# A change to a kernel

A Trainium2 kernel in raw Bass. Each change is traced through the code before it is run; then its result is given, and at the end why.

## The inputs

From the reference program:

~~~python
kernel_name = 'mk_conv_preact_d1_conv_nchw768_r2_e411df'
_drawn_inputs = setup_inputs
def setup_inputs(seed: int=0):
    np.random.seed(seed)
    _w = jnp.asarray
    def _rec_inputs():
        import jax
        import jax.numpy as jnp
        _gk = jax.random.key(seed)
        x = -0.0002221 + 1 * jax.random.normal(jax.random.fold_in(_gk, 1), (32, 384, 32, 32), jnp.float32)
        return x
    x = _rec_inputs()
    def _L0_conv_setup():
        import jax, jax.numpy as jnp
        import numpy as np
        DIM = 384
        HEADS = 12
        B, C, H, W = (32, DIM, 32, 32)
        key = jax.random.key(seed)
        k1, k2, k3, k4 = jax.random.split(key, 4)
        x = jax.random.normal(k1, (B, C, H, W), dtype=jnp.float32)
        scale = 1.0 / np.sqrt(DIM)
        qkv_w = jax.random.normal(k2, (DIM, DIM), dtype=jnp.float32) * scale
        temp = jnp.ones((HEADS, 1), dtype=jnp.float32)
        out_w = jax.random.normal(k3, (DIM, DIM), dtype=jnp.float32) * scale
        out_b = jax.random.normal(k4, (DIM,), dtype=jnp.float32) * 0.01
        return {'x': x, 'qkv_w': qkv_w, 'temp': temp, 'out_w': out_w, 'out_b': out_b}
    _L0_conv_all = _L0_conv_setup()
    _L0_conv_in = {k: v for k, v in _L0_conv_all.items() if k in ('qkv_w', 'temp', 'out_w', 'out_b')}
    del _L0_conv_all
    return {'x': x, 'L0_conv_qkv_w': _L0_conv_in['qkv_w'], 'L0_conv_temp': _L0_conv_in['temp'], 'L0_conv_out_w': _L0_conv_in['out_w'], 'L0_conv_out_b': _L0_conv_in['out_b']}
def setup_inputs(seed=0):
    import zlib
    import numpy as np
    out = dict(_drawn_inputs(seed))
    spreads = {'L0_conv_temp': (1.0, 0.6)}
    factors = {'L0_conv_out_b': 6.263}
    for name, (base, spread) in spreads.items():
        noise = np.random.default_rng([zlib.crc32(name.encode()), seed]).standard_normal(out[name].shape)
        drawn = base * np.exp(spread * noise) if base else spread * noise
        out[name] = jnp.asarray(drawn.astype(out[name].dtype))
    for name, factor in factors.items():
        out[name] = (out[name] * factor).astype(out[name].dtype)
    return out
~~~

## The kernel

This version passes the check below. Parts that the changes do not touch are left out, as marked.

~~~python
from contextlib import ExitStack
import concourse.bass as bass
from concourse import mybir
ALU = mybir.AluOpType
ACT = mybir.ActivationFunctionType
F32 = mybir.dt.float32
F32R = mybir.dt.float32r
AX_X = mybir.AxisListType.X
P = 128
GROUPS = 32
GN_EPS = 1e-5
NORM_FLOOR = 1e-12
SUM_FLOOR = 1e-8
SLOTS = 4
BANK = 512
QUAD = 32
(GN_MEASURED, GN_AGGREGATED, GN_LOGGED, GN_SEEDED, GN_SCALED, GN_RESIDUE, GN_ROOTED, GN_STEPS) = range(1, 9)
MM_AGGREGATED, MM_MEANS, MM_OFFSET, MM_SPREAD, MM_VARIANCES = range(1, 6)
BY_MATMUL = 3
HEADSUM_STEPS = 3
IDLE_TURNS = (6, 4, 8, 15)
SM_SHIFTED, SM_STEPS = 3, 8
ATTENDED = 3 + 4
U_STEPS = ATTENDED + 3
TILE_STEPS = 5
class Image:
    def __init__(self, number, slot):
        self.number, self.slot = number, slot % SLOTS
    def __add__(self, n):
        return Image(self.number + n, self.slot + n)
    def __sub__(self, n):
        return self + -n
    def follows(self, n):
        return not isinstance(self.number, int) or self.number >= n
    def counts(self, each, more=0):
        return self.number * each + more
    def of(self, dram):
        known = isinstance(self.number, int)
        return dram[self.number] if known else dram[bass.ds(self.number, 1)].squeeze(0)
FIRST = Image(0, 0)
def conv_attention(nc, x, qkv_w, temp, out_w, out_b, y):
    B, C, H, W = x.shape
    N = H * W
    HEADS = temp.shape[0]
    D = C // HEADS
    T = C // P
    HPT = P // D
    HALVES = N // BANK
    BLOCKS = N // P
    QUADS = P // QUAD
    PER_GROUP = C // GROUPS // T
# ... lines 52 to 54 left out
    with ExitStack() as ctx:
        def sb(name, shape, dt=F32):
            return ctx.enter_context(nc.sbuf_tensor(name, shape, dt))
        def pb(name, shape):
            return ctx.enter_context(nc.psum_tensor(name, shape, F32))
        def sem(name):
            return ctx.enter_context(nc.semaphore(name))
        X = sb("X", [P, SLOTS, T * N])
        XN = sb("XN", [P, T, N])
        XH = sb("XH", [P, T, N], F32R)
        XL = sb("XL", [P, T, N], F32R)
        WV = sb("WV", [P, 2, T, N])
        WS = sb("WS", [P, 2, T, N])
        UH = sb("UH", [P, T, N], F32R)
        UL = sb("UL", [P, T, N], F32R)
# ... lines 70 to 73 left out
        identity = sb("identity", [P, P])
        head_mask = sb("head_mask", [P, T, QUAD])
        ones = sb("ones", [P, P])
# ... lines 77 to 79 left out
        bias = sb("bias", [P, T])
# ... lines 81 to 93 left out
        residue = sb("residue", [P, 1])
        norm = sb("norm", [P, 2, 2])
        sumsq = sb("sumsq", [P, T])
        inv = sb("inv", [P, 2, T])
        headsum = sb("headsum", [P, T, QUAD])
        smax = sb("smax", [P, BLOCKS])
        SE = sb("SE", [P, BLOCKS, HEADS])
        ssum = sb("ssum", [P, BLOCKS])
        srec = sb("srec", [P, BLOCKS])
        PIT = sb("PIT", [P, T, QUAD + 1])
        PIB = sb("PIB", [P, T, BLOCKS * QUADS, QUAD + 1])
        pick = sb("pick", [P, T, HEADS])
        pi_tot = sb("pi_tot", [P, T])
        dots = sb("dots", [P, 4, T])
        stats_dram = nc.dram_tensor("stats_rows", [P, T * HALVES * 6], F32).ap()
        pi_dram = nc.dram_tensor("pi", [HEADS, BLOCKS * QUADS * (QUAD + 1)], F32).ap()
        acc = pb("acc", [P, T, N])
        scores = pb("scores", [P, BANK])
        ST = scores[:, N // QUADS:2 * N // QUADS].rearrange("p (b h) -> p b h", h=QUAD)
        EX = scores[:, 0:BLOCKS * HEADS].rearrange("p (b h) -> p b h", h=HEADS)
        PI = scores[:, P:P + HEADS * BLOCKS].rearrange("p (h b) -> p h b", h=HEADS)
        small = pb("small", [P, BANK])
        temp_ps = scores[:, C:C + HEADS]
        first_loaded = [sem(f"first_loaded_{t}") for t in range(T)]
        x_loaded = sem("x_loaded")
        y_stored = sem("y_stored")
        w1_loaded = sem("w1_loaded")
        w2_loaded = sem("w2_loaded")
        consts_loaded = sem("consts_loaded")
        masks_step = sem("masks_step")
        w2_mixed = sem("w2_mixed")
# ... lines 125 to 141 left out
        xl_done = sem("xl_done")
        m1_done = sem("m1_done")
        squared = sem("squared")
        w_kept = sem("w_kept")
        headsum_step = sem("headsum_step")
        scores_done = sem("scores_done")
        sm_step = sem("sm_step")
        exp_done = sem("exp_done")
        pi_written = [sem(f"pi_written_{t}") for t in range(T)]
        pi_spread = [sem(f"pi_spread_{t}") for t in range(T)]
        u_step = sem("u_step")
        tile_step = sem("tile_step")
        uh_done = sem("uh_done")
        ul_done = [sem(f"ul_done_{t}") for t in range(T)]
        m2_done = sem("m2_done")
        y_done = sem("y_done")
        def turned(k):
            if k in (T, T + 1):
                return (scores, small)[k - T][:, 0:C]
            bank = k if k < T else T * HALVES - 1
            return acc[:, bank // HALVES, (bank % HALVES) * BANK:(bank % HALVES) * BANK + C]
        raw_w1 = WV[:, 0].rearrange("p t n -> p (t n)")[:, 0:T * C].rearrange("p (t c) -> p t c", t=T)
        raw_w2 = WS[:, 0].rearrange("p t n -> p (t n)")[:, 0:T * C]
        minus_w2 = WV[:, 1].rearrange("p t n -> p (t n)")[:, 0:T * C].rearrange("p (t c) -> p t c", t=T)
        mixed_w2 = WS[:, 1].rearrange("p t n -> p (t n)")[:, 0:T * C]
        def has(j):
            return not isinstance(j.number, int) or 0 <= j.number < B
        def by_tiles(j):
            return not j.follows(1) or has(j) and not has(j + 1)
        def tile_steps(j, t, steps):
            return (T * TILE_STEPS if j.follows(1) else 0) + TILE_STEPS * t + steps
        def scale_of(t):
            return dots[:, 3, t:t + 1]
        def wait_weighed(eng, j, t):
            if by_tiles(j):
                eng.wait_ge(tile_step, tile_steps(j, t, TILE_STEPS))
            else:
                eng.wait_ge(u_step, j.counts(U_STEPS, ATTENDED + t + 1))
        def in_blocks(tile):
            return tile.rearrange("p (b n) -> p b n", n=QUAD)
        def norm_of(j):
            return norm[:, j.slot % 2, 0:1], norm[:, j.slot % 2, 1:2]
        def w_tile(j, t):
            return WV[:, j.slot % 2, t, :]
        def square_tile(j, t):
            return WS[:, j.slot % 2, t, :]
        def x_tile(j, t):
            return X[:, j.slot, t * N:(t + 1) * N]
        def write_stats(eng, j):
            if has(j):
                eng.wait_ge(gn_step, j.counts(GN_STEPS, GN_MEASURED))
                if j.follows(BY_MATMUL + 1):
                    eng.wait_ge(stats_gathered, j.counts(16, -16 * BY_MATMUL))
                eng.dma_start(stats_dram, stats[:].rearrange("p k s -> p (k s)")).then_inc(stats_written, 16)
        def gather_stats(eng, j):
            if has(j):
                eng.wait_ge(gn_step, j.counts(GN_STEPS, GN_AGGREGATED - GN_STEPS))
                eng.wait_ge(stats_written, j.counts(16, 16 - 16 * BY_MATMUL))
                rows = stats_dram.rearrange("(g k) s -> g (k s)", k=PER_GROUP).unsqueeze(1)
                eng.dma_start(gathered[:], rows.to_broadcast([GROUPS, PER_GROUP, PER_GROUP * T * HALVES * 6]))\
                        .then_inc(stats_gathered, 16)
        def pipeline(eng, step, first, last):
            loop_first, loop_end = 2, B - 2
            assert (loop_end - loop_first) % SLOTS == 0
            for i in range(first, loop_first):
                step(Image(i, i))
            with eng.Fori(loop_first, loop_end - SLOTS + 1, SLOTS) as i:
                for k in range(SLOTS):
                    step(Image(i + k, loop_first + k))
            for i in range(loop_end, last + 1):
                step(Image(i, i))
        block = ctx.enter_context(nc.Block())
        @block.sync
        def _(sp):
            def load(j):
                if has(j):
                    if j.follows(2):
                        sp.wait_ge(x_loaded, j.counts(16, -16))
                    sp.dma_start(X[:, j.slot, :], j.of(x_img)).then_inc(x_loaded, 16)
            for t in range(T):
                sp.dma_start(x_tile(FIRST, t), FIRST.of(x_img)[:, t * N:(t + 1) * N]).then_inc(first_loaded[t], 16)
            sp.dma_start(raw_w1, qkv_w.rearrange("(t p) c -> p t c", t=T)).then_inc(w1_loaded, 16)
            sp.dma_start(raw_w2, out_w.rearrange("(p t) o -> p (t o)", t=T)).then_inc(w2_loaded, 16)
            for j in range(1, SLOTS):
                load(Image(j, j))
            def store(j):
                if has(j):
                    sp.wait_ge(y_done, j.counts(T, T))
                    sp.dma_start(j.of(y_img), X[:, j.slot, :]).then_inc(y_stored, 16)
            def store_part(j, begin, end, finished):
                sp.wait_ge(y_done, j.counts(T, finished))
                columns = slice(begin, end)
                sp.dma_start(j.of(y_img)[:, columns], X[:, j.slot, columns]).then_inc(y_stored, 16)
            def spread_pi(j):
                if has(j):
                    sp.wait_ge(sm_step, j.counts(SM_STEPS, SM_STEPS))
                    for t in range(T):
                        rows = pi_dram[t * HPT:(t + 1) * HPT].rearrange("h (b q n) -> q (h b) n", b=BLOCKS, q=QUADS)
                        sp.dma_start(rows, PIT[:, t, :]).then_inc(pi_written[t], 16)
                    for t in range(T):
                        sp.wait_ge(pi_written[t], j.counts(16, 16))
                        heads = pi_dram[t * HPT:(t + 1) * HPT].unsqueeze(0)\
                            .to_broadcast([D, HPT, BLOCKS * QUADS * (QUAD + 1)])
                        sp.dma_start(PIB[:, t].rearrange("p b n -> p (b n)"), heads).then_inc(pi_spread[t], 16)
            def step(i):
                if not i.follows(2):
                    spread_pi(i)
                    return
                store(i - 2)
                if has(i - 2) and has(i + 2):
                    sp.wait_ge(y_stored, (i - 2).counts(16, 16))
                    load(i + 2)
                spread_pi(i)
            step(FIRST)
            step(FIRST + 1)
            write_stats(sp, FIRST + BY_MATMUL)
            gather_stats(sp, FIRST + BY_MATMUL)
            pipeline(sp, step, 2, B)
            last = Image(B - 1, B - 1)
            for t in range(T - 1):
                store_part(last, t * N, (t + 1) * N, t + 1)
            for h in range(HALVES):
                store_part(last, (T - 1) * N + h * BANK, (T - 1) * N + (h + 1) * BANK, T + h)
            sp.wait_ge(y_stored, (B - 1 + T - 1 + HALVES) * 16)
        @block.gpsimd
        def _(pool):
            pool.memset(identity[:], 0.0).then_inc(masks_step, 1)
            pool.memset(head_mask[:], 0.0).then_inc(masks_step, 1)
            pool.wait_ge(masks_step, 2)
            pool.affine_select(out=identity[:], in_=identity[:], compare_op=ALU.not_equal, fill=1.0, base=0,
                               pattern=[[-1, P]], channel_multiplier=1).then_inc(masks_step, 1)
            pool.wait_ge(w2_loaded, 16)
            pool.tensor_copy(mixed_w2.rearrange("p (m d h) -> p m d h", d=D, h=HPT),
                             raw_w2.rearrange("p (m h d) -> p m d h", d=D, h=HPT)).then_inc(w2_mixed, 1)
            def x_lo(j, t):
                if has(j) and j.follows(1):
                    pool.wait_ge(xn_done, j.counts(T, t + 1))
                    pool.wait_ge(xh_done, j.counts(T, t + 1))
                    pool.wait_ge(m1_done, j.counts(T))
                    pool.tensor_tensor(XL[:, t, :], XN[:, t, :], XH[:, t, :].bitcast(F32),
                                       ALU.subtract).then_inc(xl_done, 1)
            def step(i):
                for t in range(T):
                    x_lo(i + 1, t)
            pool.wait_ge(xn_done, T)
            pool.wait_ge(xh_done, T)
            pool.wait_ge(xl_done, T - 1)
            pool.tensor_tensor(XL[:, T - 1, :], XN[:, T - 1, :], XH[:, T - 1, :].bitcast(F32),
                               ALU.subtract).then_inc(xl_done, 1)
            for k in range(T):
                pool.wait_ge(w2_copied, k + 1)
                pool.tensor_tensor(W2L[:, k, :], minus_w2[:, k, :], W2H[:, k, :].bitcast(F32),
                                   ALU.subtract).then_inc(w2_lo, 1)
            step(FIRST)
            pool.wait_ge(tile_step, tile_steps(FIRST, T - 1, TILE_STEPS))
            x_lo(FIRST + 2, 0)
            pool.wait_ge(ul_done[T - 1], 1)
            x_lo(FIRST + 2, 1)
            x_lo(FIRST + 2, 2)
            pipeline(pool, step, 2, B)
        @block.scalar
        def _(act):
            act.dma_start(temp_row[:], temp.rearrange("h a -> a h")).then_inc(consts_loaded, 16)
            act.dma_start(bias[:], out_b.rearrange("(p t) -> p t", t=T)).then_inc(consts_loaded, 16)
            def group_seeds(j):
                if has(j):
                    act.wait_ge(gn_step, j.counts(GN_STEPS, GN_AGGREGATED))
                    act.activation(log_var[:], group_mv[:, 1:2], ACT.Ln, bias=gn_eps[:]).then_inc(gn_step, 1)
                    act.wait_ge(gn_step, j.counts(GN_STEPS, GN_LOGGED))
                    act.activation(seed[:], log_var[:], ACT.Exp, scale=-0.5).then_inc(gn_step, 1)
# ... lines 312 to 314 left out
            def w1_higher():
                for k in range(T):
                    act.wait_ge(weights_turned, k + 1)
                    act.activation(W1H[:, k, :], turned(k), ACT.Copy).then_inc(weights_hi, 1)
            def w2_higher():
                for k in range(T):
                    act.wait_ge(weights_turned, T + k + 1)
                    act.activation(W2H[:, k, :], turned(T + k), ACT.Copy, scale=-1.0).then_inc(weights_hi, 1)
                    act.activation(minus_w2[:, k, :], turned(T + k), ACT.Copy, scale=-1.0).then_inc(w2_copied, 1)
            def u_hi(j, t):
                if has(j):
                    wait_weighed(act, j, t)
                    if j.follows(1):
                        act.wait_ge(m2_done, j.counts(T))
                        act.wait_ge(ul_done[t], j.counts(1))
                    act.activation(UH[:, t, :], w_tile(j, t), ACT.Copy).then_inc(uh_done, 1)
            def square_w(i, t):
                if has(i):
                    act.wait_ge(m1_done, i.counts(T, t + 1))
                    if i.follows(2):
                        act.wait_ge(u_step, i.counts(U_STEPS, t + 1 - 2 * U_STEPS))
                        act.wait_ge(scores_done, i.counts(1, -1))
                    if i.follows(1):
                        act.wait_ge(headsum_step, i.counts(HEADSUM_STEPS))
                    act.activation(square_tile(i, t), acc[:, t, :], ACT.Square,
                                   accum_out=sumsq[:, t:t + 1]).then_inc(squared, 1)
            def keep_w(i, t):
                if has(i):
                    act.wait_ge(m1_done, i.counts(T, t + 1))
                    if not i.follows(2) and i.follows(1):
                        act.wait_ge(w2_lo, T)
                    if i.follows(2):
                        act.wait_ge(uh_done, i.counts(T, t + 1 - 2 * T))
                        act.wait_ge(ul_done[t], i.counts(1, -1))
                    act.activation(w_tile(i, t), acc[:, t, :], ACT.Copy).then_inc(w_kept, 1)
            def normalise(j, t):
                if has(j):
                    rstd_j, shift_j = norm_of(j)
                    act.wait_ge(gn_step, j.counts(GN_STEPS, GN_STEPS))
                    act.wait_ge(xl_done, j.counts(T, t + 1 - T))
                    act.activation(XN[:, t, :], x_tile(j, t), ACT.Identity, bias=shift_j,
                                   scale=rstd_j).then_inc(xn_done, 1)
            def x_hi(j, t):
                if has(j):
                    rstd_j, shift_j = norm_of(j)
                    act.wait_ge(gn_step, j.counts(GN_STEPS, GN_STEPS))
                    if j.follows(1):
                        act.wait_ge(m1_done, j.counts(T))
                        act.wait_ge(xl_done, j.counts(T, t + 1 - T))
                    act.activation(XH[:, t, :], x_tile(j, t), ACT.Identity, bias=shift_j,
                                   scale=rstd_j).then_inc(xh_done, 1)
            def exponentials(i):
                if has(i):
                    act.wait_ge(sm_step, i.counts(SM_STEPS, SM_SHIFTED))
                    act.activation(EX, SE[:], ACT.Exp).then_inc(exp_done, 1)
            def step(i):
                square_w(i, 0)
                keep_w(i, 0)
                u_hi(i - 1, 0)
                square_w(i, 1)
                u_hi(i - 1, 1)
                u_hi(i - 1, 2)
                square_w(i, 2)
                if has(i):
                    group_seeds(i + 1)
                keep_w(i, 1)
                keep_w(i, 2)
                normalise(i + 1, 0)
                x_hi(i + 1, 0)
                exponentials(i)
                normalise(i + 1, 1)
                x_hi(i + 1, 1)
                normalise(i + 1, 2)
                x_hi(i + 1, 2)
                write_stats(act, i + 2)
                gather_stats(act, i + 2)
            def first_steps():
                zero, one, two = FIRST, FIRST + 1, FIRST + 2
                square_w(zero, 0)
                keep_w(zero, 0)
                group_seeds(one)
                square_w(zero, 1)
                square_w(zero, 2)
                keep_w(zero, 1)
                normalise(one, 0)
                keep_w(zero, 2)
                exponentials(zero)
                normalise(one, 1)
                normalise(one, 2)
                square_w(one, 0)
                group_seeds(two)
                keep_w(one, 0)
                square_w(one, 1)
                square_w(one, 2)
                keep_w(one, 1)
                normalise(two, 0)
                u_hi(zero, 0)
                keep_w(one, 2)
                x_hi(two, 0)
                u_hi(zero, 1)
                u_hi(zero, 2)
                exponentials(one)
                for t in range(1, T):
                    normalise(two, t)
                    x_hi(two, t)
            w1_higher()
            for t in range(T):
                x_hi(FIRST, t)
            w2_higher()
            first_steps()
            pipeline(act, step, 2, B)
        @block.tensor
        def _(pe):
            def turn_weights(ks):
                columns1 = raw_w1.rearrange("p o (c k) -> p k o c", k=T)
                columns2 = mixed_w2.rearrange("p (m o c) -> p o m c", m=T, o=T)
                for k in ks:
                    for m in range(T):
                        raw = columns1[:, k, m, :] if k < T else columns2[:, k - T, m, :]
                        if k < T:
                            into = turned(k)[:, m * P:(m + 1) * P].rearrange("p (d h) -> p h d", h=HPT)
                        else:
                            into = turned(k)[:, m * P:(m + 1) * P]
                        last = pe.transpose(into, raw, identity[:])
                    last.then_inc(weights_turned, 1)
            def idle_turns(into, count):
                for _ in range(count):
                    pe.matmul(into, ones[:], ones[:], start=True, stop=True)
            def group_means(j):
                pe.wait_ge(groups_set, 2)
                pe.wait_ge(mm_gn, j.counts(MM_VARIANCES, MM_AGGREGATED))
                pe.matmul(small[:, 0:1], group_mean[:], part_mv[:, 0:1], start=True, stop=True).then_inc(mm_gn, 1)
            def group_variances(j):
                pe.wait_ge(mm_gn, j.counts(MM_VARIANCES, MM_SPREAD))
                pe.matmul(small[:, 1:2], group_mean[:], spread[:], start=True, stop=True).then_inc(mm_gn, 1)
            def term(out, m, left, right, n, k):
                w, r = left[n == 1], right[n == 2]
# ... lines 452 to 464 left out
            def acc_left(j, t):
                pe.wait_ge(y_done, j.counts(T, t + 1))
            def first_product(i, t):
                def before(n, k):
                    if t == 0 and n == 0:
                        pe.wait_ge(xh_done, i.counts(T, k + 1))
                    if t == 0 and n == 2:
                        pe.wait_ge(xl_done, i.counts(T, k + 1))
                if has(i):
                    acc_left(i - 2, t)
                    product(acc[:, t, :], t, (W1H, W1L), (XH, XL), before, {}).then_inc(m1_done, 1)
            def second_product(j, t, inside):
                def before(n, k):
                    if t == 0 and n == 0:
                        pe.wait_ge(uh_done, j.counts(T, k + 1))
                    if t == 0 and n == 2:
                        pe.wait_ge(ul_done[k], j.counts(1, 1))
                pe.wait_ge(squared, (j + 1).counts(T, t + 1))
                pe.wait_ge(w_kept, (j + 1).counts(T, t + 1))
                product(acc[:, t, :], t, (W2H, W2L), (UH, UL), before, inside).then_inc(m2_done, 1)
            def opening_product(i, order, between):
                for t, ns in order:
                    if ns == (0, 1) and i.follows(1):
                        pe.wait_ge(squared, i.counts(T, t + 1 - T))
                        pe.wait_ge(w_kept, i.counts(T, t + 1 - T))
                    for k in range(T):
                        for n in ns:
                            if t == 0 and n == 0:
                                pe.wait_ge(xh_done, i.counts(T, k + 1))
                            if t == 0 and n == 2:
                                pe.wait_ge(xl_done, i.counts(T, k + 1))
                            last = term(acc[:, t, :], t, (W1H, W1L), (XH, XL), n, k)
                        if t == T - 1 and ns == (0, 1):
                            last.then_inc(xh_read, 1)
                        elif ns == (2,) and k == T - 1:
                            last.then_inc(m1_done, 1)
                        for other in between.get((t, ns, k), ()):
                            other()
            def product_by_k(j):
                for k in range(T):
                    pe.wait_ge(uh_done, j.counts(T, k + 1))
                    for t in range(T):
                        if k == 0 and j.follows(1):
                            acc_left(j - 1, t)
                        elif k == 0:
                            pe.wait_ge(squared, (j + 1).counts(T, t + 1))
                            pe.wait_ge(w_kept, (j + 1).counts(T, t + 1))
                        for n in (0, 1):
                            term(acc[:, t, :], t, (W2H, W2L), (UH, UL), n, k)
                for t in range(T):
                    for k in range(T):
                        if t == 0:
                            pe.wait_ge(ul_done[k], j.counts(1, 1))
                        last = term(acc[:, t, :], t, (W2H, W2L), (UH, UL), 2, k)
                    last.then_inc(m2_done, 1)
            def head_sums(i):
                if not has(i):
                    return
                pe.wait_ge(headsum_step, i.counts(HEADSUM_STEPS, HEADSUM_STEPS))
                pe.wait_ge(squared, i.counts(T, T))
                if i.follows(1):
                    pe.wait_ge(sm_step, i.counts(SM_STEPS))
                for t in range(T):
                    for q in range(QUADS):
                        block_q = square_tile(i, t).rearrange("p (b q r) -> p q b r", q=QUADS, r=QUAD)[:, q]
                        last = pe.matmul(scores[q * QUAD:(q + 1) * QUAD, 0:N // QUADS], headsum[:, t, :],
                                         block_q, start=(t == 0), stop=(t == T - 1))
                last.then_inc(scores_done, 1)
            def step(i):
                if not has(i):
                    idle_turns(small[:, P:2 * P], IDLE_TURNS[3])
                    product_by_k(i - 1)
                    return
                first_product(i, 0)
                first_product(i, 1)
                first_product(i, 2)
                second_product(i - 1, 0, {(2, 0): lambda: head_sums(i)})
                second_product(i - 1, 1, {})
                second_product(i - 1, 2, {})
            pe.wait_ge(consts_loaded, 32)
            pe.wait_ge(ones_set, 1)
            pe.matmul(temp_ps, ones[0:1, :], temp_row[0:1, :], start=True, stop=True).then_inc(temp_spread, 1)
            idle_turns(acc[:, T - 1, 0:P], IDLE_TURNS[0])
            group_means(FIRST)
            pe.wait_ge(masks_step, 3)
            pe.wait_ge(w1_loaded, 16)
            turn_weights([0])
# ... lines 552 to 554 left out
            def turn_w2():
                pe.wait_ge(w2_mixed, 1)
                pe.wait_ge(temp_kept, 1)
                pe.wait_ge(gn_step, GN_AGGREGATED)
                turn_weights(range(T, 2 * T))
            hi, lo = (0, 1), (2,)
            pe.wait_ge(weights_lo, T)
            opening_product(FIRST, [(0, hi), (1, hi), (0, lo), (2, hi), (1, lo), (2, lo)],
                            {(0, hi, 2): [turn_w2],
                             (0, lo, 2): [lambda: pe.wait_ge(w2_copied, T)],
                             (2, hi, 0): [lambda: group_means(FIRST + 1)],
                             (2, hi, 2): [lambda: group_variances(FIRST + 1)]})
# ... lines 567 to 577 left out
        def _(dve):
            def at_channels(out, per_head):
                return dve.tensor_tensor(out, head_mask[:, :, 0:HEADS],
                                         per_head.unsqueeze(1).to_broadcast([P, T, HEADS]), ALU.mult)
            dve.memset(ones[:], 1.0).then_inc(ones_set, 1)
            dve.memset(gn_eps[:], GN_EPS).then_inc(ones_set, 1)
            def weights_lower(ks):
                for k in ks:
                    dve.wait_ge(weights_hi, k + 1)
                    dve.scalar_tensor_tensor(W1L[:, k, :], turned(k), 1.0, W1H[:, k, :].bitcast(F32), ALU.mult,
                                             ALU.subtract).then_inc(weights_lo, 1)
            def chain(semaphore, base):
                done = [0]
                def link(instruction, follows=True):
                    done[0] += 1
                    instruction.then_inc(semaphore, 1)
                    if follows:
                        dve.wait_ge(semaphore, base + done[0])
                return link
            def group_stats(j, tiles):
                if not has(j):
                    return
                if j.follows(1):
                    dve.wait_ge(x_loaded, j.counts(16))
                if j.follows(BY_MATMUL + 1) and tiles[0] == 0:
                    dve.wait_ge(stats_written, j.counts(16, -16 * BY_MATMUL))
                for t in tiles:
                    if not j.follows(1):
                        dve.wait_ge(first_loaded[t], 16)
                    for h in range(HALVES):
                        last = dve.bn_stats(stats[:, t * HALVES + h, :], x_tile(j, t)[:, h * BANK:(h + 1) * BANK])
                    if t == T - 1:
                        last.then_inc(gn_step, 1)
            def part_moments(j):
                dve.wait_ge(gn_step, j.counts(GN_STEPS, GN_MEASURED))
                dve.bn_aggr(part_mv[:], stats[:].rearrange("p k s -> p (k s)")).then_inc(mm_gn, 1)
# ... lines 614 to 619 left out
            def moments_kept(j):
                dve.wait_ge(mm_gn, j.counts(MM_VARIANCES, MM_VARIANCES))
                dve.tensor_copy(group_mv[:], small[:, 0:2]).then_inc(gn_step, 1)
            def group_moments(j):
                if has(j):
                    dve.wait_ge(stats_gathered, j.counts(16, 16 - 16 * BY_MATMUL))
                    dve.memset(wait_cell[:], 0.0)
                    dve.bn_aggr(group_mv[:], gathered[:]).then_inc(gn_step, 1)
# ... lines 628 to 647 left out
            def x_hi(j, t):
                rstd_j, shift_j = norm_of(j)
                dve.wait_ge(gn_step, j.counts(GN_STEPS, GN_STEPS))
                dve.wait_ge(xh_read, j.counts(T, t + 1 - T))
                dve.wait_ge(xl_done, j.counts(T, t + 1 - T))
                dve.tensor_scalar(XH[:, t, :], x_tile(j, t), rstd_j, shift_j, ALU.mult, ALU.add).then_inc(xh_done, 1)
            def x_lo(j, t):
                dve.wait_ge(xn_done, j.counts(T, t + 1))
                dve.wait_ge(xh_done, j.counts(T, t + 1))
                dve.tensor_tensor(XL[:, t, :], XN[:, t, :], XH[:, t, :].bitcast(F32), ALU.subtract)\
                    .then_inc(xl_done, 1)
            def head_sum_weights(j):
                if not has(j):
                    return
                link = chain(headsum_step, j.counts(HEADSUM_STEPS))
                dve.wait_ge(squared, j.counts(T, T))
                link(dve.tensor_scalar(inv[:, 0, :], sumsq[:], NORM_FLOOR ** 2, None, ALU.max))
                link(dve.reciprocal(inv[:, 1, :], inv[:, 0, :]))
# ... lines 666 to 679 left out
                                       smax[:].unsqueeze(2).to_broadcast([P, BLOCKS, HEADS]), ALU.subtract),
                     follows=False)
            def softmax_divide(j):
                if not has(j):
                    return
                link = chain(sm_step, j.counts(SM_STEPS, SM_SHIFTED))
                dve.wait_ge(exp_done, j.counts(1, 1))
                link(dve.tensor_reduce(ssum[:], EX, AX_X, ALU.add))
                link(dve.reciprocal(srec[:], ssum[:]))
                link(dve.tensor_tensor(PI.rearrange("p h b -> p b h"), EX,
                                       srec[:].unsqueeze(2).to_broadcast([P, BLOCKS, HEADS]), ALU.mult))
                if j.follows(1):
                    for t in range(T):
                        dve.wait_ge(pi_written[t], j.counts(16))
                link(dve.transpose(PIT[:, :, 0:QUAD], scores[:, P:P + HEADS * BLOCKS]))
                link(dve.tensor_reduce(PIT[:, :, QUAD], PIT[:, :, 0:QUAD], AX_X, ALU.add), follows=False)
            def dot(j, t):
                if has(j):
                    dve.wait_ge(pi_spread[t], j.counts(16, 16))
                    dve.wait_ge(squared, j.counts(T, t + 1))
                    dve.wait_ge(scores_done, j.counts(1, 1))
                    dve.tensor_tensor_reduce(in_blocks(square_tile(j, t)), PIB[:, t, :, 0:QUAD],
                                             in_blocks(square_tile(j, t)), 1.0, 0.0,
                                             ALU.mult, ALU.add, dots[:, 0, t:t + 1]).then_inc(u_step, 1)
            def attention(j, k):
                total, dot_all, both, inverse = pi_tot[:], dots[:, 0], dots[:, 1], dots[:, 2]
                if not has(j):
                    return
                if k > 0:
                    dve.wait_ge(u_step, j.counts(U_STEPS, T + k))
                if k == 0:
                    done = dve.tensor_reduce(total, PIB[:, :, :, QUAD], AX_X, ALU.add)
# ... lines 712 to 715 left out
                else:
                    done = dve.scalar_tensor_tensor(dots[:, 3], total, SUM_FLOOR, inverse, ALU.add, ALU.mult)
                done.then_inc(u_step, 1)
            def weigh(j, t):
                if has(j):
                    dve.wait_ge(u_step, j.counts(U_STEPS, ATTENDED))
                    dve.wait_ge(w_kept, j.counts(T, t + 1))
                    dve.scalar_tensor_tensor(in_blocks(w_tile(j, t)), in_blocks(w_tile(j, t)), dots[:, 3, t:t + 1],
                                             PIB[:, t, :, 0:QUAD], ALU.mult, ALU.mult).then_inc(u_step, 1)
            def attend_tile(j, t):
                total, dot_t, both, inverse = pi_tot[:, t:t + 1], dots[:, 0, t:t + 1], dots[:, 1, t:t + 1], dots[:, 2, t:t + 1]
                base = tile_steps(j, t, 0)
                dot(j, t)
                dve.tensor_reduce(total, PIB[:, t, :, QUAD], AX_X, ALU.add).then_inc(tile_step, 1)
                dve.wait_ge(tile_step, base + 1)
                dve.wait_ge(u_step, j.counts(U_STEPS, t + 1))
                dve.scalar_tensor_tensor(both, total, SUM_FLOOR, dot_t, ALU.add, ALU.add).then_inc(tile_step, 1)
                dve.wait_ge(tile_step, base + 2)
                dve.reciprocal(inverse, both).then_inc(tile_step, 1)
                dve.wait_ge(tile_step, base + 3)
                dve.scalar_tensor_tensor(scale_of(t), total, SUM_FLOOR, inverse, ALU.add, ALU.mult).then_inc(tile_step, 1)
                dve.wait_ge(tile_step, base + 4)
                dve.wait_ge(w_kept, j.counts(T, t + 1))
                dve.scalar_tensor_tensor(in_blocks(w_tile(j, t)), in_blocks(w_tile(j, t)), scale_of(t),
                                         PIB[:, t, :, 0:QUAD], ALU.mult, ALU.mult).then_inc(tile_step, 1)
            def finish_half(j, t, h):
                columns = slice(h * BANK, (h + 1) * BANK)
                dve.wait_ge(m2_done, j.counts(T, t + 1))
                dve.scalar_tensor_tensor(x_tile(j, t)[:, columns], acc[:, t, columns], bias[:, t:t + 1],
                                         x_tile(j, t)[:, columns], ALU.add, ALU.add).then_inc(y_done, 1)
            def last_step(j):
                finish(j - 1, 2)
                for t in range(T):
                    attend_tile(j, t)
                for t in range(T):
                    u_lo(j, t)
                finish(j, 0)
                finish(j, 1)
                for h in range(HALVES):
                    finish_half(j, 2, h)
            def u_lo(j, t):
                if has(j):
                    dve.wait_ge(uh_done, j.counts(T, t + 1))
                    wait_weighed(dve, j, t)
                    if j.follows(1):
                        dve.wait_ge(m2_done, j.counts(T))
                    dve.tensor_tensor(UL[:, t, :], w_tile(j, t), UH[:, t, :].bitcast(F32),
                                      ALU.subtract).then_inc(ul_done[t], 1)
            def finish(j, t):
                if not has(j):
                    return
                dve.wait_ge(m2_done, j.counts(T, t + 1))
                dve.scalar_tensor_tensor(x_tile(j, t), acc[:, t, :], bias[:, t:t + 1], x_tile(j, t),
                                         ALU.add, ALU.add).then_inc(y_done, 1)
            def step(i):
                if not has(i):
                    last_step(i - 1)
                    return
                finish(i - 2, 2)
                for t in range(T):
                    dot(i - 1, t)
                for k in range(4):
                    attention(i - 1, k)
                weigh(i - 1, 0)
                weigh(i - 1, 1)
                weigh(i - 1, 2)
                u_lo(i - 1, 0)
                u_lo(i - 1, 1)
                group_moments(i + 1)
                head_sum_weights(i)
                group_norm(i + 1)
                u_lo(i - 1, 2)
                group_stats(i + 2, [0])
                softmax_shift(i)
                softmax_divide(i)
                group_stats(i + 2, range(1, T))
                finish(i - 1, 0)
                finish(i - 1, 1)
            dve.wait_ge(masks_step, 3)
            dve.tensor_reduce(spans[:], identity[:].rearrange("p (g k) -> p g k", k=PER_GROUP),
                              AX_X, ALU.add).then_inc(groups_set, 1)
            dve.wait_ge(groups_set, 1)
            dve.tensor_scalar(group_mean[:].rearrange("p (g k) -> p g k", k=PER_GROUP),
                              spans[:].unsqueeze(2).to_broadcast([P, P // PER_GROUP, PER_GROUP]),
                              1.0 / PER_GROUP, None, ALU.mult).then_inc(groups_set, 1)
            group_stats(FIRST, range(T))
            part_moments(FIRST)
            def head_columns(t):
                dve.tensor_reduce(head_mask[:, t, t * HPT:(t + 1) * HPT],
                                  identity[:].rearrange("p (d h) -> p h d", h=HPT), AX_X, ALU.add).then_inc(heads_set, 1)
            head_columns(0)
            part_spreads(FIRST)
# ... lines 808 to 813 left out
            dve.wait_ge(temp_kept, 1)
            dve.tensor_reduce(temp_o[:], pick[:], AX_X, ALU.add).then_inc(temp_kept, 1)
            group_norm(FIRST)
            weights_lower(range(T))
# ... lines 818 to 825 left out
            dve.tensor_tensor(head_temp[:], head_mask[:], temp_o[:].unsqueeze(2).to_broadcast([P, T, QUAD]),
                              ALU.mult).then_inc(temp_kept, 1)
            part_spreads(one)
            moments_kept(one)
# ... lines 830 to 856 left out
_INS = ["x", "L0_conv_qkv_w", "L0_conv_temp", "L0_conv_out_w", "L0_conv_out_b"]
def kernel(**inputs):
# ... lines 859 to 864 left out
    for name in _INS:
        a = _np.ascontiguousarray(inputs[name])
        arrays[f"in_{name}"] = a
        args.append(nc.dram_tensor(f"in_{name}", a.shape, _mybir.dt.from_np(a.dtype), kind="ExternalInput").ap())
    shape = arrays["in_x"].shape
    args.append(nc.dram_tensor("out_y", shape, _mybir.dt.float32, kind="ExternalOutput").ap())
# ... lines 871 to 874 left out
~~~

## The check

Each version is built for the chip and then run in the instruction-level simulator with its race detector on. The run must end, and the outputs must be finite and agree with the reference within bounds. A version can fail by a data race, a semaphore race, a deadlock, NaN or inf, wrong values, a read of memory that it has not written, or a refusal by the build. The simulator fills memory that was never written with NaN and refuses most reads of bytes that still belong to an earlier tile. The race detector takes semaphore waits and drains, with what follows from them, as order. Queue order serves between TensorE's matmuls and transposes, except in the row-tile case below; on another engine it does not order a compute instruction's write after an earlier compute instruction's read, whatever the distance. It also counts as data races, when nothing orders them, two engines on one PSUM bank and 32-partition quadrant, reads included; two matmuls from different row tiles of one tiling mode into one bank and quadrant; and two Pool instructions in which different Q7 cores both read or both write the same 16 partitions, the cores being counted from each operand's start partition. A wait on an engine's compute instruction covers its earlier compute instructions. Most reads of SBUF or PSUM bytes last written under another tensor's name are refused, padding included.

## Change 1, to the kernel above

~~~diff
--- before.py
+++ after.py
@@ -18,7 +18,7 @@
 MM_AGGREGATED, MM_MEANS, MM_OFFSET, MM_SPREAD, MM_VARIANCES = range(1, 6)
 BY_MATMUL = 3
 HEADSUM_STEPS = 3
-IDLE_TURNS = (6, 4, 8, 15)
+IDLE_TURNS = (6, 4, 8)
 SM_SHIFTED, SM_STEPS = 3, 8
 ATTENDED = 3 + 4
 U_STEPS = ATTENDED + 3
@@ -100,6 +100,7 @@
         SE = sb("SE", [P, BLOCKS, HEADS])
         ssum = sb("ssum", [P, BLOCKS])
         srec = sb("srec", [P, BLOCKS])
+        pi_heads = sb("pi_heads", [P, BLOCKS, HPT])
         PIT = sb("PIT", [P, T, QUAD + 1])
         PIB = sb("PIB", [P, T, BLOCKS * QUADS, QUAD + 1])
         pick = sb("pick", [P, T, HEADS])
@@ -108,11 +109,12 @@
         stats_dram = nc.dram_tensor("stats_rows", [P, T * HALVES * 6], F32).ap()
         pi_dram = nc.dram_tensor("pi", [HEADS, BLOCKS * QUADS * (QUAD + 1)], F32).ap()
         acc = pb("acc", [P, T, N])
-        scores = pb("scores", [P, BANK])
+        spread_ps = pb("spread_ps", [P, 2, BANK])
+        scores = spread_ps[:, 1]
         ST = scores[:, N // QUADS:2 * N // QUADS].rearrange("p (b h) -> p b h", h=QUAD)
         EX = scores[:, 0:BLOCKS * HEADS].rearrange("p (b h) -> p b h", h=HEADS)
         PI = scores[:, P:P + HEADS * BLOCKS].rearrange("p (h b) -> p h b", h=HEADS)
-        small = pb("small", [P, BANK])
+        small = spread_ps[:, 0]
         temp_ps = scores[:, C:C + HEADS]
         first_loaded = [sem(f"first_loaded_{t}") for t in range(T)]
         x_loaded = sem("x_loaded")
@@ -151,6 +153,11 @@
         pi_spread = [sem(f"pi_spread_{t}") for t in range(T)]
         u_step = sem("u_step")
         tile_step = sem("tile_step")
+        tile_held = sem("tile_held")
+        heads_kept = sem("heads_kept")
+        heads_widened = sem("heads_widened")
+        rows_spread = sem("rows_spread")
+        totals_kept = sem("totals_kept")
         uh_done = sem("uh_done")
         ul_done = [sem(f"ul_done_{t}") for t in range(T)]
         m2_done = sem("m2_done")
@@ -168,6 +175,12 @@
             return not isinstance(j.number, int) or 0 <= j.number < B
         def by_tiles(j):
             return not j.follows(1) or has(j) and not has(j + 1)
+        def by_pe(j):
+            return j.follows(1) and by_tiles(j)
+        def pe_spread(j):
+            return 1
+        def rows_moved(j, t, more=0):
+            return j.counts(16, more - (16 if t == 0 and False else 0))
         def tile_steps(j, t, steps):
             return (T * TILE_STEPS if j.follows(1) else 0) + TILE_STEPS * t + steps
         def scale_of(t):
@@ -185,6 +198,8 @@
             return WV[:, j.slot % 2, t, :]
         def square_tile(j, t):
             return WS[:, j.slot % 2, t, :]
+        def wide_heads(j):
+            return square_tile(j + 1, 0)
         def x_tile(j, t):
             return X[:, j.slot, t * N:(t + 1) * N]
         def write_stats(eng, j):
@@ -235,11 +250,12 @@
             def spread_pi(j):
                 if has(j):
                     sp.wait_ge(sm_step, j.counts(SM_STEPS, SM_STEPS))
-                    for t in range(T):
+                    tiles = range(1 if by_pe(j) else 0, T)
+                    for t in tiles:
                         rows = pi_dram[t * HPT:(t + 1) * HPT].rearrange("h (b q n) -> q (h b) n", b=BLOCKS, q=QUADS)
                         sp.dma_start(rows, PIT[:, t, :]).then_inc(pi_written[t], 16)
-                    for t in range(T):
-                        sp.wait_ge(pi_written[t], j.counts(16, 16))
+                    for t in tiles:
+                        sp.wait_ge(pi_written[t], rows_moved(j, t, 16))
                         heads = pi_dram[t * HPT:(t + 1) * HPT].unsqueeze(0)\
                             .to_broadcast([D, HPT, BLOCKS * QUADS * (QUAD + 1)])
                         sp.dma_start(PIB[:, t].rearrange("p b n -> p (b n)"), heads).then_inc(pi_spread[t], 16)
@@ -367,6 +383,19 @@
                 if has(i):
                     act.wait_ge(sm_step, i.counts(SM_STEPS, SM_SHIFTED))
                     act.activation(EX, SE[:], ACT.Exp).then_inc(exp_done, 1)
+            def widen_heads(j):
+                act.wait_ge(heads_kept, pe_spread(j))
+                if j.follows(1):
+                    act.wait_ge(u_step, (j - 1).counts(U_STEPS, 1))
+                act.activation(wide_heads(j).rearrange("p (b d h) -> p b d h", b=BLOCKS, d=D),
+                               pi_heads[:].unsqueeze(2).to_broadcast([P, BLOCKS, D, HPT]), ACT.Copy)\
+                    .then_inc(heads_widened, 1)
+            def totals(j):
+                act.wait_ge(rows_spread, pe_spread(j))
+                if j.follows(1):
+                    act.wait_ge(u_step, (j - 1).counts(U_STEPS, 2))
+                act.activation(square_tile(j + 1, 1), spread_ps[:].rearrange("p k n -> p (k n)"), ACT.Copy,
+                               accum_out=pi_tot[:, 0:1]).then_inc(totals_kept, 1)
             def step(i):
                 square_w(i, 0)
                 keep_w(i, 0)
@@ -422,7 +451,17 @@
                 x_hi(FIRST, t)
             w2_higher()
             first_steps()
-            pipeline(act, step, 2, B)
+            pipeline(act, step, 2, B - 1)
+            last = Image(B - 1, B - 1)
+            widen_heads(last)
+            totals(last)
+            u_hi(last, 0)
+            act.wait_ge(m2_done, last.counts(T))
+            act.wait_ge(xl_done, last.counts(T, T))
+            act.wait_ge(m1_done, last.counts(T, T))
+            act.activation(XN[:, 0, :], acc[:, T - 1, :], ACT.Identity, bias=bias[:, T - 1:T]).then_inc(tile_held, 1)
+            u_hi(last, 1)
+            u_hi(last, 2)
         @block.tensor
         def _(pe):
             def turn_weights(ks):
@@ -504,7 +543,9 @@
                 for k in range(T):
                     pe.wait_ge(uh_done, j.counts(T, k + 1))
                     for t in range(T):
-                        if k == 0 and j.follows(1):
+                        if k == 0 and j.follows(1) and t == T - 1:
+                            pe.wait_ge(tile_held, 1)
+                        elif k == 0 and j.follows(1):
                             acc_left(j - 1, t)
                         elif k == 0:
                             pe.wait_ge(squared, (j + 1).counts(T, t + 1))
@@ -530,16 +571,23 @@
                         last = pe.matmul(scores[q * QUAD:(q + 1) * QUAD, 0:N // QUADS], headsum[:, t, :],
                                          block_q, start=(t == 0), stop=(t == T - 1))
                 last.then_inc(scores_done, 1)
+            def spread_heads(j):
+                pe.wait_ge(heads_widened, pe_spread(j))
+                pe.wait_ge(sm_step, j.counts(SM_STEPS, SM_STEPS))
+                for b in range(BLOCKS):
+                    last = pe.transpose(spread_ps[:].rearrange("p k n -> p (k n)")[:, b * P:(b + 1) * P],
+                                        wide_heads(j)[:, b * P:(b + 1) * P], identity[:])
+                last.then_inc(rows_spread, 1)
             def step(i):
                 if not has(i):
-                    idle_turns(small[:, P:2 * P], IDLE_TURNS[3])
                     product_by_k(i - 1)
                     return
+                late = not has(i + 1)
                 first_product(i, 0)
                 first_product(i, 1)
                 first_product(i, 2)
                 second_product(i - 1, 0, {(2, 0): lambda: head_sums(i)})
-                second_product(i - 1, 1, {})
+                second_product(i - 1, 1, {(1, 2): lambda: spread_heads(i)} if late else {})
                 second_product(i - 1, 2, {})
             pe.wait_ge(consts_loaded, 32)
             pe.wait_ge(ones_set, 1)
@@ -686,16 +734,20 @@
                 dve.wait_ge(exp_done, j.counts(1, 1))
                 link(dve.tensor_reduce(ssum[:], EX, AX_X, ALU.add))
                 link(dve.reciprocal(srec[:], ssum[:]))
+                if by_pe(j):
+                    dve.tensor_tensor(pi_heads[:], EX[:, :, 0:HPT],
+                                      srec[:].unsqueeze(2).to_broadcast([P, BLOCKS, HPT]), ALU.mult).then_inc(heads_kept, 1)
                 link(dve.tensor_tensor(PI.rearrange("p h b -> p b h"), EX,
                                        srec[:].unsqueeze(2).to_broadcast([P, BLOCKS, HEADS]), ALU.mult))
                 if j.follows(1):
                     for t in range(T):
-                        dve.wait_ge(pi_written[t], j.counts(16))
+                        if j.follows(2) or rows_moved(j, t) > 0:
+                            dve.wait_ge(pi_written[t], rows_moved(j, t))
                 link(dve.transpose(PIT[:, :, 0:QUAD], scores[:, P:P + HEADS * BLOCKS]))
                 link(dve.tensor_reduce(PIT[:, :, QUAD], PIT[:, :, 0:QUAD], AX_X, ALU.add), follows=False)
             def dot(j, t):
                 if has(j):
-                    dve.wait_ge(pi_spread[t], j.counts(16, 16))
+                    dve.wait_ge(pi_spread[t], rows_moved(j, t, 16))
                     dve.wait_ge(squared, j.counts(T, t + 1))
                     dve.wait_ge(scores_done, j.counts(1, 1))
                     dve.tensor_tensor_reduce(in_blocks(square_tile(j, t)), PIB[:, t, :, 0:QUAD],
@@ -722,11 +774,23 @@
                     dve.wait_ge(w_kept, j.counts(T, t + 1))
                     dve.scalar_tensor_tensor(in_blocks(w_tile(j, t)), in_blocks(w_tile(j, t)), dots[:, 3, t:t + 1],
                                              PIB[:, t, :, 0:QUAD], ALU.mult, ALU.mult).then_inc(u_step, 1)
-            def attend_tile(j, t):
+            def attend_tile(j, t, within=()):
                 total, dot_t, both, inverse = pi_tot[:, t:t + 1], dots[:, 0, t:t + 1], dots[:, 1, t:t + 1], dots[:, 2, t:t + 1]
                 base = tile_steps(j, t, 0)
-                dot(j, t)
-                dve.tensor_reduce(total, PIB[:, t, :, QUAD], AX_X, ALU.add).then_inc(tile_step, 1)
+                if t == 0 and by_pe(j):
+                    rows = spread_ps[:].rearrange("p k (b n) -> p (k b) n", n=QUAD)
+                    dve.wait_ge(rows_spread, pe_spread(j))
+                    dve.wait_ge(squared, j.counts(T, t + 1))
+                    dve.tensor_tensor_reduce(in_blocks(square_tile(j, t)), rows, in_blocks(square_tile(j, t)), 1.0, 0.0,
+                                             ALU.mult, ALU.add, dot_t).then_inc(u_step, 1)
+                    dve.wait_ge(totals_kept, pe_spread(j))
+                    dve.memset(wait_cell[:], 0.0).then_inc(tile_step, 1)
+                else:
+                    rows = PIB[:, t, :, 0:QUAD]
+                    dot(j, t)
+                    dve.tensor_reduce(total, PIB[:, t, :, QUAD], AX_X, ALU.add).then_inc(tile_step, 1)
+                for other in within:
+                    other()
                 dve.wait_ge(tile_step, base + 1)
                 dve.wait_ge(u_step, j.counts(U_STEPS, t + 1))
                 dve.scalar_tensor_tensor(both, total, SUM_FLOOR, dot_t, ALU.add, ALU.add).then_inc(tile_step, 1)
@@ -736,19 +800,22 @@
                 dve.scalar_tensor_tensor(scale_of(t), total, SUM_FLOOR, inverse, ALU.add, ALU.mult).then_inc(tile_step, 1)
                 dve.wait_ge(tile_step, base + 4)
                 dve.wait_ge(w_kept, j.counts(T, t + 1))
-                dve.scalar_tensor_tensor(in_blocks(w_tile(j, t)), in_blocks(w_tile(j, t)), scale_of(t),
-                                         PIB[:, t, :, 0:QUAD], ALU.mult, ALU.mult).then_inc(tile_step, 1)
+                dve.scalar_tensor_tensor(in_blocks(w_tile(j, t)), in_blocks(w_tile(j, t)), scale_of(t), rows,
+                                         ALU.mult, ALU.mult).then_inc(tile_step, 1)
+            def finish_held(j):
+                dve.wait_ge(tile_held, 1)
+                dve.tensor_tensor(x_tile(j, T - 1), XN[:, 0, :], x_tile(j, T - 1), ALU.add).then_inc(y_done, 1)
             def finish_half(j, t, h):
                 columns = slice(h * BANK, (h + 1) * BANK)
                 dve.wait_ge(m2_done, j.counts(T, t + 1))
                 dve.scalar_tensor_tensor(x_tile(j, t)[:, columns], acc[:, t, columns], bias[:, t:t + 1],
                                          x_tile(j, t)[:, columns], ALU.add, ALU.add).then_inc(y_done, 1)
             def last_step(j):
-                finish(j - 1, 2)
-                for t in range(T):
+                for t in range(1, T):
                     attend_tile(j, t)
                 for t in range(T):
                     u_lo(j, t)
+                finish_held(j - 1)
                 finish(j, 0)
                 finish(j, 1)
                 for h in range(HALVES):
@@ -790,6 +857,8 @@
                 softmax_divide(i)
                 group_stats(i + 2, range(1, T))
                 finish(i - 1, 0)
+                if not has(i + 1):
+                    attend_tile(i, 0)
                 finish(i - 1, 1)
             dve.wait_ge(masks_step, 3)
             dve.tensor_reduce(spans[:], identity[:].rearrange("p (g k) -> p g k", k=PER_GROUP),
~~~

### Trace

1. Diff, hunk by hunk.
 - `IDLE_TURNS` loses its fourth entry. Its user, `idle_turns(small..., IDLE_TURNS[3])`, goes too.
 - New SBUF tensor `pi_heads` [128, 8, 4].
 - `scores` and `small` become halves 1 and 0 of one two-bank PSUM tensor, `spread_ps`.
 - New semaphores: `tile_held`, `heads_kept`, `heads_widened`, `rows_spread`, `totals_kept`.
 - New helpers: `by_pe`, `pe_spread`, `rows_moved`, `wide_heads`.
 - `spread_pi` skips tile 0 where `by_pe` holds.
 - Scalar gains `widen_heads`, `totals` and a tail after step 31.
 - Tensor waits on `tile_held` for tile 2, gains `spread_heads`, and loses the idle matmuls.
 - Vector writes `pi_heads`, runs `attend_tile(31, 0)` inside step 31, and replaces `finish(30, 2)` by `finish_held`.

2. Sizes: B=32, T=3, N=1024, BLOCKS=8, HPT=4, D=32. PSUM holds `acc` in 6 banks and `spread_ps` in 2, so 8 in total as before. SBUF grows by 8*4*4 = 128 bytes. `scores` is now an access pattern and not a handle. Its slices and rearranges remain dim-0 partitions plus free columns, so every user still gets one 2 KiB bank.

3. For which images does `by_pe` hold? Image 0 fails `follows(1)`. A symbolic image has `has(j + 1)` true, so it fails. Image 30 has a successor. Only image 31 passes. `rows_moved(j, t)` is j*16 plus `more`, since `t == 0 and False` is false. `softmax_divide(31)` waits for 496 on each `pi_written`, which images 0 to 30 supply. Tile 0 of image 31 raises neither `pi_written[0]` nor `pi_spread[0]`, and `attend_tile(31, 0)` takes the branch that waits for neither. These counts close.

4. Are the values of the new path right? `pi_heads[r, b, h]` is EX times `srec`, with EX partition r as position b*128+r. `widen_heads` writes column b*128 + d*4 + h. The transpose therefore gives row p, column b*128+r the value for head p%4. The old broadcast filled partitions in (D, HPT) order, so it also gave partition p head p%4. Tile 0 owns heads 0 to 3, matching `EX[:, :, 0:HPT]`. Layout and values agree.

5. Can `widen_heads(31)` overwrite live bytes? `wide_heads(31)` is `square_tile` of image 32, slot 0, so WS[:, 0, 0], last used by image 30. The wait is u_step >= 301, which `dot(30, 0)` meets. That dot itself waited for `scores_done` of image 30, so the matmuls that read the tile are finished. `heads_kept` covers the write of `pi_heads`. Closed by `act.wait_ge(u_step, (j - 1).counts(U_STEPS, 1))`.

6. Is the transpose target free? `spread_heads(31)` waits for `heads_widened` >= 1 and sm_step >= 256. The second follows all of image 31's softmax steps, the last reader of `scores` among them (the PIT transpose). `small` was last used in the opening, and the Vector and Scalar instructions that read it there are earlier than those waits. Eight 128-column transposes fill the two banks, four each, so none crosses a bank. Fp32 in and fp32 out is legal in PSUM, and `identity` was set long before.

7. Does the order of engines deadlock? Tensor meets `spread_heads(31)` inside `second_product(30, 1)`, after `head_sums(31)` in `second_product(30, 0)`. Vector then runs `softmax_shift` and `softmax_divide`, raising `heads_kept` and sm_step to 256 with no need of tile 1's product. Scalar finishes step 31 through `exponentials(31)` and widens. Vector's `finish(30, 0)` needs m2_done 91, raised before `spread_heads`. `attend_tile(31, 0)` needs `rows_spread` and `totals_kept`, neither of which depends on `finish(30, 1)`. No cycle appears.

8. The tail: Scalar waits for m2_done 93, xl_done 96 and m1_done 96, then copies `acc[:, 2]` with bias to XN[:, 0]. Pool's reads of XN are covered by xl_done 96. Tensor's rewriting of `acc[:, 2]` waits for `tile_held`, and `finish_held` waits for it too before raising y_done to 93. `acc_left(30, 0)` and `acc_left(30, 1)` need 91 and 92, both raised in step 31. The old `finish(30, 2)` in the last step took its m2_done wait with it, and the Scalar wait replaces it. Tile_step for image 31 runs from 16 to 20 for tile 0, then on. This closes.

9. `totals` writes `pi_tot[:, 0:1]`. Could `attention(30, 3)` still be reading it? Scalar waits for `rows_spread`, which followed sm_step 256, which followed `attention(30, 3)` on Vector. A wait on an engine's compute instruction covers its earlier compute instructions, so this is ordered. `attention` is partly left out, but its printed last branch is the reader.

10. Who touches `spread_ps` after the transposes? On Scalar:
 `act.wait_ge(rows_spread, pe_spread(j))`, then u_step >= 302, then an activation reading `spread_ps[:]`, all 128 partitions of both banks.
 On Vector, in `attend_tile(31, 0)`:
 `dve.wait_ge(rows_spread, pe_spread(j))`, squared >= 94, then `tensor_tensor_reduce` with `rows`, again all of `spread_ps`.
 Does anything put one after the other? Both are released by the same `rows_spread` increment. The u_step value Scalar asks for, 302, comes from `dot(30, 1)`, long past; the new reduce raises u_step only to 311. The squared value 94 comes from `square_w(31, 0)`, earlier than `totals` on Scalar. Vector's wait on `totals_kept` is written after the reduce:
 `dve.wait_ge(totals_kept, pe_spread(j))`, followed by the memset. It therefore orders only the later instructions.

11. Could `finish(30, 0)`, just before on Vector, hold the reduce back? It waits for m2_done 91 and touches `acc`, so it gives no edge to `totals`. In the other direction, Scalar waits for nothing that Vector raises after the reduce before `totals` issues. The pair stays unordered: Scalar and Vector both read banks 0 and 1 of `spread_ps` in all four quadrants. The Trainium skill's PSUM page states that a ScalarE read against a VectorE read of one bank and quadrant raises the collision error, and the check counts reads.

12. Other accesses of the same bytes: the weighting in `attend_tile(31, 0)` reads `rows` after `totals_kept`, so it is ordered after Scalar's read. Nothing on Tensor writes `spread_ps` again, as the idle matmuls into `small` are gone. The values would be right if the reads did not collide.

13. Weighing: counts, layout, buffer reuse and progress all close. The one fault is the pair of reads in step 10, which no printed wait separates on any schedule, since the order is missing from the code and not merely from the timing. Semaphore increments each have one producer and rising thresholds, so no semaphore race competes. The forecast is a data race by PSUM bank conflict between `totals` and the reduce of `attend_tile(31, 0)`.

Verdict before the run: it fails with a data race (chance of passing: 5 in 100).

### Result

The version failed with a data race.

~~~text
PsumBankConflict: PSUM bank conflict (core 0): DVE READ(spread_ps) and the earlier Activation READ(spread_ps) both use PSUM bank 6, partitions 0-31, and nothing orders them: the earlier instruction is Activation instruction #636 and engine DVE is only synchronized with Activation instructions through #635.
Prior Instruction I-1193 : ACT Activation wait:S[u_step]>=302 out=[dt.float32@WS_set+1024:[[6144, 128], [1, 1024]], dt.float32@pi_tot_set:[[3, 128], [1, 1]]] in=[dt.float32@spread_ps_set:[[1024, 128], [1, 1024]], 0, 1, 0] func=ActivationFunctionType.Copy  update:S[totals_kept]++1
Current Instruction I-3522 : DVE TENSOR_TENSOR_REDUCE wait:S[squared]>=94 out=[dt.float32@WS_set+3072:[[6144, 128], [1, 1024]], dt.float32@dots_set:[[12, 128], [1, 1]]] in=[dt.float32@spread_ps_set:[[1024, 128], [1, 1024]], dt.float32@WS_set+3072:[[6144, 128], [1, 1024]], 0, 1] isa_opcode=174 verify=True op_name=TENSOR_TENSOR_REDUCE rd1_en=True subdim=0 shape=CustomDveShape.TTSS imm2=0.0 row=1 perf_max=0 stateful=False 
~~~

## Trying a fix

Step 10 found this fault: in bank 6, the DVE reduce I-3522, synchronized only through Activation #635, meets #636, the `totals` read I-1193. A repair can put the `totals_kept` wait before the reduce; the weighting's later read stays covered.

~~~diff
--- before.py
+++ after.py
@@ -781,8 +781,8 @@
                     rows = spread_ps[:].rearrange("p k (b n) -> p (k b) n", n=QUAD)
                     dve.wait_ge(rows_spread, pe_spread(j))
+                    dve.wait_ge(totals_kept, pe_spread(j))
                     dve.wait_ge(squared, j.counts(T, t + 1))
                     dve.tensor_tensor_reduce(in_blocks(square_tile(j, t)), rows, in_blocks(square_tile(j, t)), 1.0, 0.0,
                                              ALU.mult, ALU.add, dot_t).then_inc(u_step, 1)
-                    dve.wait_ge(totals_kept, pe_spread(j))
                     dve.memset(wait_cell[:], 0.0).then_inc(tile_step, 1)
                 else:
~~~

The reduce now starts only after `totals` has finished reading both banks, so the two reads are ordered. The new risk is a deadlock, but `totals` needs only `rows_spread` and `u_step` at 302, both raised without this reduce or `finish(30, 1)`. No count changes, and `pi_tot` remains covered. A fault hidden in the tail or in left-out lines is the remaining, small risk. Chance of passing: 90 in 100.

The patched version passed the check.

The run confirms that the order closes the bank conflict and brings no deadlock, and the check found no second fault; it was not run on a chip. The moved wait cures the fault and keeps all parts of the change. It gives up any overlap of the reduce with `totals`. By the printed code the opposite order would also serve, with `totals` waiting for `u_step` 311, which the reduce raises; that version was not run.

## Why change 1 failed

The rule is the check's: two engines on one PSUM bank and quadrant need an order between them, reads included. The Trainium skill's PSUM page agrees. Before the change the broadcast rows and their totals came from `PIB` in SBUF, and Vector alone read them, so no PSUM bank was shared here.

A chip would be harmed if the reads overlap: that page measured ScalarE-read against VectorE-read raising `PSUM_COLLISION` with mostly wrong data. This kernel on a chip is not run.

The trace in hindsight. The forecast was right. Step 10 decided it, by placing the `totals_kept` wait after the reduce, and step 11 rightly added that reads count. The thresholds of step 10 recount: 302 is 30*10 + 2, 94 is 31*3 + 1, 311 is 31*10 + 1, and the first two appear in the message. Step 9 touches the partly left-out `attention`, but leans on its printed last branch. Step 12 holds too: the weighting's read was already ordered, so the patched version had to order the reduce alone. Step 13 is wrong that the semaphores each have one producer: `gn_step` is raised by Vector in `group_stats` and by Scalar in `group_seeds`. The five new semaphores do have one producer each, so its forecast does not suffer. The failing run settles the bank conflict; the pass of the patched version fits the other closures but isolates none of them.

To carry over. When a change lets two engines access one PSUM bank and quadrant, reads included, check that a wait or a chain of waits puts one access after the other. A shared producer's semaphore alone releases both, and a wait placed after an access does not hold that access back.
